# A change to a kernel

A Trainium2 kernel in raw Bass. Each change is traced through the code before it is run; then its result is given, and at the end why.

## The inputs

From the reference program:

~~~python
kernel_name = 'mk_gnn_preln_d4_gnn_r8_3448a7'
~~~

The reference program's inputs, by name, type and shape:

~~~text
x: float32 [12500, 16]
src: int32 [412500]
dst: int32 [412500]
edge_attr_16: float32 [412500, 16]
edge_attr_6: float32 [412500, 6]
edge_attr_8: float32 [412500, 8]
edge_type_90: int32 [412500]
edge_weight: float32 [412500]
node_vec1: float32 [12500, 1]
L0_gnn_weight: float32 [16]
L0_gnn_self_loop_weight: float32 []
L1_gnn_W_msg_tp: float32 [16, 8, 16]
L1_gnn_W_msg_lin: float32 [16, 16]
L1_gnn_W_upd_tp: float32 [16, 16, 16]
L1_gnn_W_upd_lin: float32 [16, 16]
L2_gnn_Ws: float32 [16, 16]
L2_gnn_Wa: float32 [1, 48]
L2_gnn_weight: float32 [30, 16, 16]
L2_gnn_w_comp: float32 [90, 30]
L3_gnn_kW1: float32 [6, 128]
L3_gnn_kb1: float32 [128]
L3_gnn_kW2: float32 [128, 128]
L3_gnn_kb2: float32 [128]
L3_gnn_kW3: float32 [128, 256]
L3_gnn_kb3: float32 [256]
L3_gnn_root_W: float32 [4, 16, 16]
L3_gnn_root_b: float32 [4, 16]
~~~

## The kernel

This version passes the check below. Parts that the changes do not touch are left out, as marked.

~~~python
from contextlib import ExitStack, contextmanager
import numpy as np
import concourse.bass as bass
from concourse import mybir
F32 = mybir.dt.float32
I32 = mybir.dt.int32
BF16 = mybir.dt.bfloat16
F16 = mybir.dt.float16
F8 = mybir.dt.float8e4
ALU = mybir.AluOpType
ACT = mybir.ActivationFunctionType
AX = mybir.AxisListType.X
P = 128
N = 12500
E = 412500
D = 16
NQ = -(-N // P)
NP_ = P * NQ
C = 12
G = 4
GROUPS = C // G
HALVES = 2
RING = 4
T = -(-E // (P * C * HALVES)) * C * HALVES
EP = P * T
TURNS = T // (C * HALVES)
DD = D * D
CHUNKS = T // C
CE = C * P
CW = C + 1
TURN_GROUPS = HALVES * GROUPS
GE = G * P
RELS = 90
BASES = 30
KDIM = 128
EDIM = 6
EDGE8 = 8
DEPTH = 4
LN_EPS = 1e-5
OWNERS = P // D
RANGE = NP_ // OWNERS
BANK = 4
RCOLS = RANGE // BANK
# ... lines 44 to 49 stand in the diff
HOT_IS = 2.0 ** -5
ADDED = 8
HOT = C - ADDED
BLOCKS = -(-NQ // 8)
class Chain:
    def __init__(self, eng, sem, base=0):
        self.eng, self.sem, self.base, self.n = eng, sem, base, 0
    def step(self, ins):
        ins.then_inc(self.sem, 1)
        self.n += 1
        self.eng.wait_ge(self.sem, self.base + self.n)
def unique(nc, name):
    return f"{name}_{nc.next_id()}"
@contextmanager
def phase(nc, *names):
    sems = [nc.alloc_semaphore(unique(nc, n)) for n in names]
    with nc.Block() as block:
        yield (block, *sems)
    nc.clear_and_free_semaphores(sems)
    nc.all_engine_barrier()
# ... lines 70 to 72 left out
def bcast(ap, axis, n):
    v = ap.unsqueeze(axis)
    return v.broadcast_to([n if k == axis else s for k, s in enumerate(v.shape)])
def build(nc, a, out):
    with ExitStack() as ctx:
        def sb(name, shape, dt=F32, where=ctx):
            return where.enter_context(nc.sbuf_tensor(unique(nc, name), shape, dt))
        def ps(name, shape, where, dt=F32):
            return where.enter_context(nc.psum_tensor(unique(nc, name), shape, dt))
        def dram(name, shape, dt=F32):
            return nc.dram_tensor(name, shape, dt).ap()
        table16 = dram("table16", (NP_, D))
        table32 = dram("table32", (NP_, 2 * D))
        sums16 = dram("sums16", (EP + P, D))
        sums32 = dram("sums32", (EP + P, 2 * D))
        scattered = dram("scattered", (NP_, D))
        added = [dram(f"added{y}", (NP_ + P, D)) for y in range(ADDED)]
        place_row = dram("place_row", (EP + 2 * CE,))
        range_row = dram("range_row", (EP + 2 * CE,), F16)
# ... lines 92 to 97 stand in the diff
        agg = sb("agg", [P, NQ * 2 * D])
        tmp = sb("tmp", [P, NQ * D])
        rows = sb("rows", [P, NQ * 2 * D])
        x3, h3, tmp3 = (v[:, :].rearrange("p (q f) -> p q f", f=D) for v in (x, h, tmp))
# ... lines 102 to 117 left out
        lanes = sb("lanes", [P, KT])
# ... lines 119 to 123 left out
        fold_rel = sb("fold_rel", [P, D + 1])
        zero_b = sb("zero_b", [P, 512], BF16)
        w_scale = sb("w_scale", [P, D])
        slw = sb("slw", [P, 1])
        w_msg = sb("w_msg", [P, D])
# ... lines 129 to 134 stand in the diff
        b2 = sb("b2", [KDIM, 1])
        root_b = sb("root_b", [P, DEPTH, D])
        bd_lin = sb("bd_lin", [P, P])
        bd_out = sb("bd_out", [P, P])
        bd_root = sb("bd_root", [P, DEPTH, P])
        bd_upd = sb("bd_upd", [P, 8, DD])
        places = ctx.enter_context(ExitStack())
        srange = sb("srange", [P, T], where=places)
        splace = sb("splace", [P, T], where=places)
        SB = dict(locals())
# ... lines 145 to 178 left out
def constants(nc, a, SB):
# ... lines 180 to 208 left out
    with ExitStack() as ctx:
        ii = ctx.enter_context(nc.sbuf_tensor(unique(nc, "iota_i32"), [P, RANGE], I32))
        with phase(nc, "zeroed", "loaded", "iota_made", "dve_step") as (block, zeroed, loaded, iota_made, dve_step):
            @block.gpsimd
            def _(pool):
                pool.iota(ii[:, :], pattern=[[1, RANGE]], base=0, channel_multiplier=0).then_inc(iota_made, 1)
                pool.wait_ge(dve_step, 3)
                pool.iota(ii[:, 0:1], pattern=[[0, 1]], base=0, channel_multiplier=1).then_inc(iota_made, 1)
            @block.sync
            def _(sp):
                for dst, src in loads:
                    sp.dma_start(dst, src).then_inc(loaded, 16)
                sp.wait_ge(zeroed, 5)
                for dst, src in blocks:
                    sp.dma_start(dst, src).then_inc(loaded, 16)
                for sums, w in ((g("sums16"), D), (g("sums32"), 2 * D)):
                    sp.dma_start(sums[EP:EP + P, :], g("rows")[:, 0:w]).then_inc(loaded, 16)
                sp.wait_ge(loaded, 16 * (len(loads) + len(blocks) + 2))
# ... lines 227 to 249 left out
    c.step(dve.scalar_tensor_tensor(out=rest, in0=whole, scalar=-float(base), in1=key, op0=ALU.mult, op1=ALU.add))
    c.step(dve.tensor_scalar(t_f, rest, 0.0, None, ALU.is_lt))
    c.step(dve.tensor_tensor(whole, whole, t_f, ALU.subtract))
    c.step(dve.scalar_tensor_tensor(out=rest, in0=t_f, scalar=float(base), in1=rest, op0=ALU.mult, op1=ALU.add))
    c.step(dve.tensor_scalar(t_f, rest, float(base), None, ALU.is_ge))
    c.step(dve.tensor_tensor(whole, whole, t_f, ALU.add))
    c.step(dve.scalar_tensor_tensor(out=rest, in0=t_f, scalar=-float(base), in1=rest, op0=ALU.mult, op1=ALU.add))
def destinations(nc, a, SB):
    contw, joins = SB["contw"], SB["joins"]
    with ExitStack() as ctx:
# ... lines 260 to 269 left out
        with phase(nc, "loaded", "diag_made", "row_made", "falls_made", "total_made", "dve_step") as (
                block, loaded, diag_made, row_made, falls_made, total_made, dve_step):
            @block.sync
            def _(sp):
                sp.dma_start(ti[:, :], a["dst"]).then_inc(loaded, 16)
            @block.tensor
            def _(pe):
                pe.wait_ge(diag_made, 1)
                pe.matmul(first_row[:, :], ones[:, :], diag[:, :], start=True, stop=True).then_inc(row_made, 1)
                pe.wait_ge(falls_made, 1)
                pe.matmul(total[:, :], ones[:, :], small[:, 6:7], start=True, stop=True).then_inc(total_made, 1)
            @block.vector
            def _(dve):
# ... lines 283 to 293 left out
                dve.tensor_copy(small[:, 0:1], tf[:, T - 1:T]).then_inc(diag_made, 1)
# ... lines 295 to 322 left out
            def _(sp):
                sp.dma_start(ti[:, :], a["src"]).then_inc(loaded, 16)
            @block.vector
            def _(dve):
                c = Chain(dve, dve_step)
                dve.wait_ge(loaded, 16)
                c.step(dve.tensor_copy(tf[:, :], ti[:, :]))
                split_index(dve, c, tf[:, :], RANGE, SB["srange"][:, :], SB["splace"][:, :], ti[:, :], tmp[:, :])
def source_rows(nc, a, SB):
    with ExitStack() as ctx:
        def sb(name, shape, dt):
            return ctx.enter_context(nc.sbuf_tensor(unique(nc, name), shape, dt))
# ... lines 335 to 338 left out
        with phase(nc, "loaded", "types_in", "types_made", "made", "stored", "dve_step") as (block, loaded, types_in, types_made, made, stored, dve_step):
            @block.sync
            def _(sp):
                sp.dma_start(ti[:, :], a["src_row"]).then_inc(loaded, 16)
                sp.dma_start(types_i[:, :], a["edge_type_90"].rearrange("(p t) -> p t", p=P)).then_inc(types_in, 16)
                sp.wait_ge(types_made, 1)
                sp.dma_start(SB["type_row"].rearrange("(p t) -> p t", p=P), types16[:, :]).then_inc(stored, 16)
                sp.wait_ge(made, 1)
                for row, v in ((SB["place_row"], key), (SB["range_row"], range16)):
                    sp.dma_start(row[0:EP].rearrange("(p t) -> p t", p=P), v[:, :]).then_inc(stored, 16)
                    sp.dma_start(row[EP:EP + 2 * CE].rearrange("(p t) -> p t", p=P), v[:, 0:2 * C]).then_inc(stored, 16)
                sp.wait_ge(stored, 80)
            @block.vector
            def _(dve):
                c = Chain(dve, dve_step)
                dve.wait_ge(loaded, 16)
                c.step(dve.tensor_copy(key[:, :], ti[:, :]))
                dve.wait_ge(types_in, 16)
                dve.tensor_copy(types16[:, :], types_i[:, :]).then_inc(types_made, 1)
                split_index(dve, c, key[:, :], RANGE, own[:, :], key[:, :], ti[:, :], tf[:, :])
                c.step(dve.tensor_scalar(key[:, :], key[:, :], PLACE_SHIFT, None, ALU.add))
                dve.tensor_copy(range16[:, :], own[:, :]).then_inc(made, 1)
def relation_weights(nc, a, SB):
    with ExitStack() as ctx:
# ... lines 363 to 367 left out
        wa = ctx.enter_context(nc.sbuf_tensor(unique(nc, "wa"), [D, 3], F32))
        war = ctx.enter_context(nc.sbuf_tensor(unique(nc, "wa_rep"), [D, 3, P], F32))
        p_rel = ctx.enter_context(nc.psum_tensor(unique(nc, "p_rel"), [RELS, DD], F32))
        wsr = ctx.enter_context(nc.sbuf_tensor(unique(nc, "ws_rep"), [D, OWNERS, D], F32))
        p_vec = ctx.enter_context(nc.psum_tensor(unique(nc, "p_vec"), [P, 3 * D], F32))
        p_col = ctx.enter_context(nc.psum_tensor(unique(nc, "p_col"), [P, 1], F32))
        with phase(nc, "loaded", "rep_made", "pe_done", "copied", "stored", "reloaded", "dve_step") as (
                block, loaded, rep_made, pe_done, copied, stored, reloaded, dve_step):
            @block.sync
            def _(sp):
                sp.dma_start(basis[:, :, :], a["rel_basis"]).then_inc(loaded, 16)
                sp.dma_start(comp[:, :], a["rel_comp"]).then_inc(loaded, 16)
                sp.dma_start(ws[:, :], a["L2_gnn_Ws"]).then_inc(loaded, 16)
                sp.dma_start(wa[:, :], a["wa_cols"]).then_inc(loaded, 16)
                sp.wait_ge(copied, 1)
                sp.dma_start(SB["rel_flat"].rearrange("(i r o) -> r i o", i=D, r=RELS), made[:, :, :]).then_inc(stored, 16)
                sp.wait_ge(stored, 16)
                sp.dma_start(back[:, :, :], SB["rel_flat"].rearrange("(r i o) -> r i o", r=RELS, i=D)).then_inc(reloaded, 16)
            @block.tensor
            def _(pe):
                pe.wait_ge(loaded, 64)
                pe.wait_ge(rep_made, 2)
                pe.matmul(p_rel[:, :], comp[:, :], basis[:, :, :].rearrange("b i o -> b (i o)"), start=True, stop=True)
                for k in range(3):
                    pe.matmul(p_vec[:, k * D:(k + 1) * D], war[:, k, :], ws[:, :], start=True, stop=True)
                mm = pe.matmul(p_col[:, :], wsr[:, :, :].rearrange("d o f -> d (o f)"), wa[:, 0:1], start=True, stop=True)
                mm.then_inc(pe_done, 1)
            @block.vector
            def _(dve):
                dve.wait_ge(loaded, 64)
                dve.tensor_copy(war[:, :, :], bcast(wa[:, :], 2, P)).then_inc(rep_made, 1)
                dve.tensor_copy(wsr[:, :, :], bcast(ws[:, :], 1, OWNERS)).then_inc(rep_made, 1)
# ... lines 400 to 428 left out
        def _(act):
            act.wait_ge(var_made, 1)
            act.activation(root, var, ACT.Sqrt).then_inc(root_made, 1)
# ... lines 432 to 434 left out
        def _(sp):
            sp.dma_start(table.rearrange("(p q) f -> p (q f)", p=P), rows[:, :]).then_inc(stored, 16)
            sp.wait_ge(stored, 16)
# ... lines 438 to 458 left out
def gather_chunk(pool, dst, width, table, idx, done, tiles=C):
    for j in range(tiles):
        pool.indirect_dma_start(
            out=dst[:, j * width:(j + 1) * width], out_offset=None, in_=table,
            in_offset=bass.IndirectOffsetOnAxis(ap=idx[:, j:j + 1], axis=0)).then_inc(done, 16)
def edge_pass(nc, a, SB, kind, table):
# ... lines 465 to 467 left out
    FW = D + 1 if kind == "relational" else D
    fold = SB["fold_rel"] if kind == "relational" else SB["fold"]
    XH = -(-X // 4)
    XC = X * P // max(XH, 1)
# ... lines 472 to 477 left out
    sums_v = sums[0:EP, :].rearrange("(p t) f -> p (t f)", p=P)
    contw = SB["contw"]
    tail = SB["agg"]
    with ExitStack() as ctx:
        def sb(name, shape, dt=F32):
            return ctx.enter_context(nc.sbuf_tensor(unique(nc, name), shape, dt))
        def ps(name, shape):
            return ctx.enter_context(nc.psum_tensor(unique(nc, name), shape, F32))
        src_at = sb("src_at", [P, T], I32)
# ... lines 487 to 492 left out
        if X:
            tparts = sb("tparts", [P, PIECES, KT, P], BF16)
# ... lines 495 to 502 left out
        if kind == "weighted":
            weights = sb("weights", [P, T])
# ... lines 505 to 515 left out
        if kind == "relational":
            types = sb("types", [RELS, HALVES, CE], F16)
            onehot = sb("onehot", [RELS, HALVES, CE], BF16)
            attr = sb("attr", [P, HALVES, C * D])
            eprod = sb("eprod", [P, C * D])
# ... lines 521 to 527 stand in the diff
            h2 = sb("h2", [KDIM, 2, GE])
            wcopy = sb("wcopy", [P, GROUPS, G * DD])
        names = ["weights_in", "first_in", "src_in", "idx_made", "got_in0", "got_in1", "got_in2", "got_in3",
                 "got_used0", "got_used1", "got_used2", "got_used3", "attr_in0", "attr_in1",
                 "attr_used0", "attr_used1", "w_made", "w_used", "h1_made", "h1_ready", "h2_made", "h2_ready",
                 "hot_made", "hot_used", "out_made", "stored0", "stored1", "dve_step", "run_cleared", "turn_open", "fetch_open",
# ... lines 534 to 536 left out
        with phase(nc, *names) as (block, *sems):
            S = dict(zip(names, sems))
            got_in, got_used = ([S[f"{n}{r}"] for r in range(RING)] for n in ("got_in", "got_used"))
            attr_in, attr_used, stored, place_in, range_in = (
                [S[f"{n}0"], S[f"{n}1"]] for n in ("attr_in", "attr_used", "stored", "place_in", "range_in"))
            kept_out = [S[f"kept{n}"] for n in range(GROUPS)]
            w_landed = [S[f"w_in{n}"] for n in range(HALVES * GROUPS)]
            w_made, w_used, dve_step, out_made = S["w_made"], S["w_used"], S["dve_step"], S["out_made"]
            @block.sync
            def _(sp):
                def load_whole():
# ... lines 548 to 550 left out
                    for s in range(PIECES):
                        sp.dma_start(whole[s * LAST:(s + 1) * LAST, KT - 1, :].rearrange("r (o f) -> r o f", o=OWNERS),
                                     table_v[(KT - 1) * P:RANGE, :, :]).then_inc(S["whole_in"], 16)
                def load(k, r, q, at):
                    i, b = q * (RING // HALVES) + r // HALVES, r % HALVES
                    first = at is not None and at < HALVES
                    if not first:
                        if kind in ("relational", "kernel_net"):
                            sp.wait_ge(attr_used[b], i)
                    if kind == "relational":
# ... lines 561 to 567 stand in the diff
                                sp.wait_ge(w_used, k * 2 - (1 if g < GROUPS - 1 else 0))
                            sp.dma_start(w_in[:, b, g, :], SB["kept"][b][bass.ds(i * GROUPS + g, 1), :, :].rearrange("k p w -> (k p) w")).then_inc(w_landed[b * GROUPS + g], 16)
                    if X and (at is None or at + AHEAD < CHUNKS):
                        sp.wait_ge(S["places_hot"], k + AHEAD)
                        sp.wait_ge(S["picked_made"], k + AHEAD)
# ... lines 573 to 579 left out
                def keep(k, b, i):
                    for g in range(GROUPS):
                        sp.wait_ge(S["w_copied"], k * GROUPS + g + 3)
                        sp.dma_start(SB["kept"][b][bass.ds(i * GROUPS + g, 1), :, :].rearrange("k p w -> (k p) w"),
                                     wcopy[:, g, :]).then_inc(kept_out[g], 16)
                def load_places(k, b):
                    sp.dma_start(place_b[:, b, :], SB["place_row"][bass.ds(k * CE + J0 * P, XE)].partition_broadcast(P)).then_inc(place_in[b], 16)
                def load_ranges(k, b):
                    sp.dma_start(range_b[:, b, :], SB["range_row"][bass.ds(k * CE + J0 * P, XE)].partition_broadcast(P)).then_inc(range_in[b], 16)
                def store(k, b):
                    sp.wait_ge(out_made, k + 1)
                    sp.dma_start(sums_v[:, bass.ts(k, C * F)], outb[:, b, :, :].rearrange("p j f -> p (j f)")).then_inc(stored[b], 16)
                sp.dma_start(src_at[:, 0:EARLY * C], a["src"][:, 0:EARLY * C]).then_inc(S["first_in"], 16)
                sp.dma_start(src_at[:, EARLY * C:T], a["src"][:, EARLY * C:T]).then_inc(S["src_in"], 16)
# ... lines 594 to 614 left out
            def _(pool):
                def chunk(k, r, q, at):
                    if at is None or at >= RING:
                        if kind == "kernel_kept":
                            pool.wait_ge(S["rows_made"], k - RING + 1)
                        else:
                            pool.wait_ge(got_used[r], q)
                    pool.wait_ge(S["idx_made"], k + 1)
                    pool.sem_inc(S["turn_open"], 1)
                    gather_chunk(pool, got[:, r, :], W, table, idx[:, r, :], got_in[r], J0)
                rounds(pool, chunk)
            @block.tensor
            def _(pe):
                def in_place_sums(b, shares):
                    for q in shares:
                        for t in SHARES[q]:
                            for s in range(PIECES if t < KT - 1 else 1):
                                for h in range(XH):
                                    mm = pe.matmul(in_place[b][:, h, :], tparts[:, s, t, :], place_hot[:, b, t, h * XC:(h + 1) * XC],
                                                   start=(t == 0 and s == 0), stop=(t == KT - 1))
                        if q == GROUPS - 1:
                            mm.then_inc(S["in_place_made"], 1)
                def in_row_sums(k, b, at=None):
# ... lines 638 to 643 left out
                    for j in range(X):
                        mm = pe.matmul(in_row[b][:, j * FW:(j + 1) * FW], picked[:, j * P:(j + 1) * P], fold[:, :], start=True, stop=True)
                    mm.then_inc(S["in_row_made"], 1)
# ... lines 647 to 667 left out
                if kind == "weighted":
                    pe.matmul(hist[:, :], SB["zero_b"][:, 0:P], SB["zero_b"][:, 0:NQ], start=True, stop=False, skip_group_check=True)
                    def weighted_chunk(k, b, at):
                        fetch_ahead(k, b, at)
                        pe.wait_ge(S["hot_made"], k + 1)
                        for j in range(C):
                            mm = pe.matmul(hist[:, :], ohp[:, b, j, :], ohq[:, b, j, :], start=False, stop=False, skip_group_check=True)
                        mm.then_inc(S["hot_used"], 1)
                    whole_turns(weighted_chunk)
                    return
                def matrices(s, s2, weights, moving_parts):
                    pe.wait_ge(S["w_copied"] if kind == "kernel_net" else w_used, s + 1)
                    for j in range(G):
                        for m, moving in enumerate(moving_parts):
                            mm = pe.matmul(wmat[s2][:, j * DD:(j + 1) * DD], weights[:, j * P:(j + 1) * P], moving,
                                           start=(m == 0), stop=(m == len(moving_parts) - 1))
                    mm.then_inc(w_made, 1)
                if kind == "relational":
                    def relational_chunk(k, b, at):
                        pe.wait_ge(S["hot_made"], k + 1)
                        more = at is None or at + 1 < CHUNKS
                        for g in range(GROUPS):
                            if g == 0 and more:
                                pe.wait_ge(S["places_hot"], k + 2)
                            matrices(k * GROUPS + g, (b * GROUPS + g) % 2, onehot[:, b, g * GE:(g + 1) * GE],
                                     [SB["wrel"][:, m, :] for m in range(PIECES)])
# ... lines 694 to 697 left out
                    whole_turns(relational_chunk)
                    return
                if kind == "kernel_kept":
                    whole_turns(fetch_ahead)
                    return
# ... lines 703 to 711 stand in the diff
                    pe.wait_ge(S["h2_ready"], i * TURN_GROUPS + n + 1)
                    pe.matmul(h2p[n % 2][:, :], SB["k2"][:, :], h1[:, n % 2, :], start=True, stop=True).then_inc(S["h2_made"], 1)
                def layer3(i, n):
                    pe.wait_ge(S["h2_ready"], i * TURN_GROUPS + n + 3)
                    matrices(i * TURN_GROUPS + n, n % 2, h2[:, n % 2, :], [SB["k3"][:, :]])
# ... lines 717 to 728 left out
            def _(act):
                if kind == "kernel_net":
                    def gelu1(i, n):
                        act.wait_ge(S["h1_made"], i * TURN_GROUPS + n + 1)
                        act.wait_ge(S["h2_made"], i * TURN_GROUPS + n + 1)
                        act.activation(h1[:, n % 2, :], h1p[n % 2][:, :], ACT.Gelu_apprx_tanh, bias=SB["b1"][:, 0:1]).then_inc(S["h1_ready"], 1)
# ... lines 735 to 750 left out
                def spread_mask(k, b, first):
                    if not first:
                        act.wait_ge(S["scanned"], k - 1)
                    act.activation(mask[:, b, :, :], bcast(contw[:, bass.ts(k, CW)], 1, F), ACT.Copy).then_inc(S["mask_made"], 1)
                def turn_out(k, b, i, first):
# ... lines 756 to 758 left out
                    act.activation(outb[:, b, :, :].rearrange("p j f -> p f j"), run[:, b, :, 1:CW], ACT.Copy).then_inc(out_made, 1)
                def rows_over(k, b, r, q, first):
# ... lines 761 to 763 left out
                    act.activation(rows_p[b], got[:, r, 0:J0 * W], ACT.Copy).then_inc(S["rows_made"], 1)
# ... lines 765 to 790 left out
                if kind == "weighted":
                    act.dma_start(SB["starts"][0:EP, :].rearrange("(p n t) f -> p n (t f)", p=P, n=CHUNKS),
                                  bcast(SB["zero_b"][:, 0:2 * C * D].bitcast(F32), 1, CHUNKS)).then_inc(S["cleared"], 16)
# ... lines 794 to 807 left out
            def _(dve):
# ... lines 809 to 818 left out
                def hot_relations(k, i, b, at):
                    dve.wait_ge(attr_in[b], (i + 1) * 32)
# ... lines 821 to 832 left out
                def next_idx(k, r, q, at):
                    if at is None or at >= RING:
                        dve.wait_ge(got_in[r], q * (16 * J0))
                    dve.tensor_copy(idx[:, r, :], src_at[:, bass.ts(k, C)]).then_inc(S["idx_made"], 1)
# ... lines 837 to 907 left out
                def matrix_chunk(k, r, q, at):
# ... lines 909 to 922 left out
                    def product(g):
                        s2 = (b * GROUPS + g) % 2
                        if kind == "kernel_net":
# ... lines 926 to 930 left out
                            dve.tensor_tensor(wcopy[:, g, :].rearrange("p (j d) -> p j d", j=G), wmat[s2][:, :].rearrange("p (j d) -> p j d", j=G),
                                              bcast(SB["b3"][:, :], 1, G), ALU.add).then_inc(S["w_copied"], 1)
# ... lines 933 to 937 left out
                        dve.tensor_tensor(
                            prod[:, s2, :].rearrange("p (j o i) -> p j o i", j=G, o=D),
                            w.rearrange("p (j o i) -> p j o i", j=G, o=D),
                            bcast(rows_v[:, g * G:(g + 1) * G, 0:D], 2, D), ALU.mult).then_inc(w_used, 1)
# ... lines 942 to 978 left out
                def split_table():
                    dve.wait_ge(S["whole_in"], 16 * (KT - 1 + PIECES))
# ... lines 981 to 1018 left out
            def _(pe):
                pe.wait_ge(scanned, 1)
                pe.matmul(off[:, :], SB["upper"][:, :], incl[:, NQ - 1:NQ], start=True, stop=True).then_inc(offset, 1)
# ... lines 1022 to 1040 left out
def collect(nc, SB, sums, F, depth=None):
    agg, h, tmp = SB["agg"], SB["h"], SB["tmp"]
    with ExitStack() as ctx:
# ... lines 1044 to 1048 left out
        with phase(nc, "carried", "fix_in", "fix_made", "fix_out", "all_in", "turned_p", "turned_s", "mapped", "taken") as (
                block, carried, fix_in, fix_made, fix_out, all_in, turned_p, turned_s, mapped, taken):
            @block.tensor
            def _(pe):
                pe.matmul(carry, SB["joins"][:, :], agg[:, 0:F], start=True, stop=True).then_inc(carried, 1)
                if depth is None:
                    return
                for n in range(BLOCKS):
                    c0, places, w = blockwise(n)
                    if n >= 2:
                        pe.wait_ge(taken, n - 1)
                    pe.transpose(pt[n % 2][0:w, :], h[:, c0:c0 + w], SB["ident"][:, :]).then_inc(turned_p, 1)
                    pe.wait_ge(turned_s, n + 1)
                    pe.matmul(pz[n % 2][:, 0:w], hT[0:w, n % 2, :], SB["bd_root"][0:w, depth, 0:w], start=True, stop=True).then_inc(mapped, 1)
            @block.vector
            def _(dve):
# ... lines 1065 to 1069 left out
                for n in range(BLOCKS):
# ... lines 1071 to 1076 left out
                    dve.tensor_tensor(tmp[:, c0:c0 + w].rearrange("p (q f) -> p q f", f=D), pz[n % 2][:, 0:w].rearrange("p (q f) -> p q f", f=D),
                                      bcast(SB["root_b"][:, depth, :], 1, places), ALU.add).then_inc(taken, 1)
            @block.gpsimd
            def _(pool):
                at = bass.IndirectOffsetOnAxis(ap=SB["fix_at"][:, 0:1], axis=0)
# ... lines 1082 to 1085 left out
                for q in range(NQ):
                    pool.indirect_dma_start(
                        out=agg[:, q * F:(q + 1) * F], out_offset=None, in_=sums,
                        in_offset=bass.IndirectOffsetOnAxis(ap=SB["node_at"][:, q:q + 1], axis=0)).then_inc(all_in, 16)
                pool.wait_ge(all_in, 16 * NQ)
def node_update_0(nc, SB):
    x, h, h3, tmp, tmp3 = SB["x"], SB["h"], SB["h3"], SB["tmp"], SB["tmp3"]
    agg3 = SB["agg"][:, 0:NQ * D].rearrange("p (q f) -> p q f", f=D)
    with phase(nc, "dve_step") as (block, dve_step):
        @block.vector
        def _(dve):
            c = Chain(dve, dve_step)
            c.step(dve.tensor_tensor(tmp3, agg3, bcast(SB["w_scale"][:, :], 1, NQ), ALU.mult))
            c.step(dve.scalar_tensor_tensor(out=tmp[:, :], in0=h[:, :], scalar=SB["slw"][:, 0:1], in1=tmp[:, :], op0=ALU.mult, op1=ALU.add))
            c.step(dve.tensor_tensor(tmp[:, :], tmp[:, :], h[:, :], ALU.add))
# ... lines 1101 to 1112 stand in the diff
                    pool.indirect_dma_start(
                        out=SB["starts"], out_offset=bass.IndirectOffsetOnAxis(ap=SB["first_at"][:, q:q + 1], axis=0),
                        in_=SB["h"][:, q * D:(q + 1) * D], in_offset=None).then_inc(placed, 16)
                pool.wait_ge(at_in, 16)
                pool.indirect_dma_start(
                    out=SB["head"][:, :], out_offset=None, in_=table,
                    in_offset=bass.IndirectOffsetOnAxis(ap=head_at[:, 0:1], axis=0)).then_inc(head_in, 16)
                pool.wait_ge(placed, 16 * NQ)
                pool.wait_ge(head_in, 16)
def rows_unsorted(nc, a, SB, table):
    starts_v = SB["starts"][0:EP, :].rearrange("(p t) f -> p (t f)", p=P)
    parts_v = table.rearrange("(o r) f -> r o f", o=OWNERS)
    dst_flat = a["dst_row"].rearrange("p t -> (p t)")
    FOURS = T // G
    with ExitStack() as ctx:
        def sb(name, shape, dt=F32):
            return ctx.enter_context(nc.sbuf_tensor(unique(nc, name), shape, dt))
        whole = sb("table_whole", [P, KT, P])
        parts = sb("table_cuts", [P, PIECES, KT, P], BF16)
        key_i = sb("key_i", [P, GE], I32)
        key = sb("key", [P, GE])
        own = sb("own", [P, GE])
        place = sb("place", [P, GE])
        t_f = sb("t_f", [P, GE])
        t_i = sb("t_i", [P, GE], I32)
        hot = sb("hot", [P, KT, GE], BF16)
        picked = sb("picked", [P, GE])
        found = sb("found", [P, G * D])
        in_place = ctx.enter_context(nc.psum_tensor(unique(nc, "in_place"), [P, GE], F32))
        in_row = ctx.enter_context(nc.psum_tensor(unique(nc, "in_row"), [P, 512], F32))
        with phase(nc, "zeroed", "table_in", "key_in", "hot_made", "placed", "picked_made", "rows_made", "found_made", "stored", "dve_step") as (
                block, zeroed, table_in, key_in, hot_made, placed, picked_made, rows_made, found_made, stored, dve_step):
# ... lines 1145 to 1149 left out
            def _(sp):
                def turn(k, first):
                    if not first:
                        sp.wait_ge(hot_made, k)
                    sp.dma_start(key_i[:, :], dst_flat[bass.ts(k, GE)].partition_broadcast(P)).then_inc(key_in, 16)
                    sp.wait_ge(found_made, k + 1)
                    sp.dma_start(starts_v[:, bass.ts(k, G * D)], found[:, :]).then_inc(stored, 16)
# ... lines 1157 to 1164 left out
            def _(pe):
                def turn(k, first):
                    pe.wait_ge(hot_made, k + 1)
                    for t in range(KT):
                        for s in range(PIECES):
                            mm = pe.matmul(in_place[:, :], parts[:, s, t, :], hot[:, t, :],
                                           start=(t == 0 and s == 0), stop=(t == KT - 1 and s == PIECES - 1))
                    mm.then_inc(placed, 1)
                    pe.wait_ge(picked_made, k + 1)
                    for j in range(G):
                        mm = pe.matmul(in_row[:, j * D:(j + 1) * D], picked[:, j * P:(j + 1) * P], SB["fold"][:, 0:D], start=True, stop=True)
                    mm.then_inc(rows_made, 1)
# ... lines 1177 to 1179 left out
            def _(dve):
                def turn(k, first):
# ... lines 1182 to 1186 left out
                        ins = dve.tensor_scalar(hot[:, t, :], place[:, :], SB["lanes"][:, t:t + 1], None, ALU.is_equal)
                    ins.then_inc(hot_made, 1)
                    dve.wait_ge(placed, k + 1)
# ... lines 1190 to 1206 left out
def edge_pass_scatter(nc, a, SB):
    SPLITS = 3
    clear_added(nc, SB)
    with ExitStack() as late:
        result = SB["rows"][:, 0:RANGE]
        ctx = late.enter_context(ExitStack())
        def sb(name, shape, dt=F32):
            return ctx.enter_context(nc.sbuf_tensor(unique(nc, name), shape, dt))
        contw = SB["contw"]
        starts_v = SB["starts"][0:EP, :].rearrange("(p t) f -> p (t f)", p=P)
        attr = sb("attr", [P, HALVES, CE])
# ... lines 1218 to 1230 left out
        before = agg_b[:, HALVES * ADDED * P:(HALVES + 1) * ADDED * P].rearrange("p (y q) -> p y q", y=ADDED)
# ... lines 1232 to 1244 left out
        with ExitStack() as pctx:
            acc = [pctx.enter_context(nc.psum_tensor(unique(nc, f"acc{k}"), [P, 512], F32)) for k in range(BANK)]
            xrep = [pctx.enter_context(nc.psum_tensor(unique(nc, f"xrep{k}"), [P, GE], F32)) for k in range(2)]
            msg = pctx.enter_context(nc.psum_tensor(unique(nc, "msg"), [P, 512], F32))
# ... lines 1249 to 1251 left out
            with phase(nc, *names) as (block, *sems):
                S = dict(zip(names, sems))
                attr_in, st_in, src_in = ([S[f"{n}0"], S[f"{n}1"]] for n in ("attr_in", "st_in", "src_in"))
# ... lines 1255 to 1265 left out
                def _(sp):
                    def load(k, b, i, at):
                        if at is None or at >= HALVES:
                            sp.wait_ge(S["turned"], k - 1)
                        sp.dma_start(st[:, b, :], starts_v[:, bass.ts(k, C * D)]).then_inc(st_in[b], 16)
                        if at is None or at >= HALVES:
                            sp.wait_ge(S["outer_made"], (k - 1) * GROUPS)
                        sp.dma_start(attr[:, b, :], bcast(a["edge_attr_8"][:, bass.ts(k, CE)], 0, D)).then_inc(attr_in[b], 16)
                        if at is None or at >= HALVES:
                            sp.wait_ge(S["same_made"], k - 1)
                        sp.dma_start(src_b[:, b, :], src_flat[bass.ds(k * CE + HOT * P, ADDED * P)].partition_broadcast(P)).then_inc(src_in[b], 16)
# ... lines 1277 to 1295 left out
                def _(pe):
                    for k in range(BANK):
                        pe.matmul(acc[k][:, 0:RCOLS], SB["zero_b"][:, 0:P], SB["zero_b"][:, 0:RCOLS], start=True, stop=False, skip_group_check=True)
                    def repeat_rows(k, b, g, at):
# ... lines 1300 to 1303 left out
                        for j in range(G):
                            x_j = rows_r[:, b, g * G + j, :, :].rearrange("p f j -> p (f j)")
                            mm = pe.transpose(xrep[(b * GROUPS + g) % 2][:, j * P:(j + 1) * P], x_j, SB["ident"][:, :])
                        mm.then_inc(S["xrep_made"], 1)
                    def messages(k, b, g, at):
# ... lines 1309 to 1311 left out
                        for j in range(G):
                            t = g * G + j
                            mm = pe.matmul(msg[:, t * D:(t + 1) * D], outer[:, (b * GROUPS + g) % 2, j * P:(j + 1) * P], SB["w_msg"][:, :], start=True, stop=True)
                        mm.then_inc(S["msg_made"], 1)
                    def scatter(k, b, j):
# ... lines 1317 to 1319 left out
                        for s in range(SPLITS):
                            for c in range(BANK):
                                mm = pe.matmul(acc[c][:, 0:RCOLS], spread[:, b, j, s, :], hot[:, b, j, c * RCOLS:(c + 1) * RCOLS],
# ... lines 1323 to 1325 left out
                    def sum_same(k, b, at):
# ... lines 1327 to 1329 left out
                        for y in range(ADDED):
                            mm = pe.matmul(summed_v[:, y, :, :], same[:, b, y, :], parts_v[:, b, :, HOT + y, :], start=True, stop=True)
# ... lines 1332 to 1383 left out
                def _(dve):
# ... lines 1385 to 1405 left out
                    def cut(k, b, c, at):
# ... lines 1407 to 1415 left out
                        dve.sem_inc(S["cut"], 1)
# ... lines 1417 to 1499 left out
        def _(dve):
            dve.memset(zeros[:, 0:NQ * D], 0.0).then_inc(zeroed, 1)
        @block.sync
        def _(sp):
            sp.wait_ge(zeroed, 1)
            for y, table in enumerate(SB["added"]):
                sp.dma_start(table[0:NP_, :].rearrange("(p q) f -> p (q f)", p=P), zeros[:, 0:NQ * D]).then_inc(stored, 16)
                sp.dma_start(table[NP_:NP_ + P, :], zeros[:, 0:D]).then_inc(stored, 16)
            sp.wait_ge(stored, 16 * 2 * ADDED)
# ... lines 1509 to 1513 left out
        def _(sp):
            for y in range(ADDED):
                if y >= 2:
                    sp.wait_ge(taken, y - 1)
                sp.dma_start(halves[y % 2], SB["added"][y][0:NP_, :].rearrange("(p q) f -> p (q f)", p=P)).then_inc(table_in[y % 2], 16)
        @block.vector
        def _(dve):
            for y in range(ADDED):
                dve.wait_ge(table_in[y % 2], 16 * (y // 2 + 1))
                if y >= 1:
                    dve.wait_ge(taken, y)
                dve.tensor_tensor(agg, agg, halves[y % 2], ALU.add).then_inc(taken, 1)
# ... lines 1526 to 1533 left out
            def _(pe):
                with when(pe, SB, only_unsorted):
                    for n in range(pieces):
                        w = min(P, RANGE - n * P)
                        if n >= 2:
                            pe.wait_ge(turned_s, n - 1)
                        pe.transpose(tp[n % 2][0:w, :], result[:, n * P:n * P + w], SB["ident"][:, :]).then_inc(turned_p, 1)
            @block.vector
            def _(dve):
                with when(dve, SB, only_unsorted):
                    for n in range(pieces):
                        w = min(P, RANGE - n * P)
                        dve.wait_ge(turned_p, n + 1)
                        dve.tensor_copy(turned[0:w, n, :], tp[n % 2][0:w, :]).then_inc(turned_s, 1)
            @block.sync
            def _(sp):
                with when(sp, SB, only_unsorted):
                    for n in range(pieces):
                        w = min(P, RANGE - n * P)
                        sp.wait_ge(turned_s, n + 1)
                        sp.dma_start(out_v[n * P:n * P + w, :, :], turned[0:w, n, :].rearrange("r (o f) -> r o f", o=OWNERS)).then_inc(stored, 16)
                    sp.wait_ge(stored, 16 * pieces)
                    sp.dma_start(agg3, SB["scattered"].rearrange("(p q) f -> p q f", p=P)).then_inc(loaded, 16)
                    sp.wait_ge(loaded, 16)
def sum_unsorted(nc, a, SB, sums, F):
    SPLITS = 3
    HOTS = 8
# ... lines 1561 to 1563 left out
    with ExitStack() as ctx:
        def sb(name, shape, dt=F32):
            return ctx.enter_context(nc.sbuf_tensor(unique(nc, name), shape, dt))
# ... lines 1567 to 1580 left out
        acc = [ctx.enter_context(nc.psum_tensor(unique(nc, f"acc{k}"), [P, 512], F32)) for k in range(BANK)]
        tp = [ctx.enter_context(nc.psum_tensor(unique(nc, f"tp{k}"), [P, 512], F32)) for k in range(2)]
        with phase(nc, "loaded", "spread_made", "hot_made", "hot_used", "dve_step", "summed", "turned_p", "turned_s", "stored", "back") as (
# ... lines 1584 to 1610 left out
            def _(pe):
                def part_sums(part):
                    def scatter(k, first):
                        pe.wait_ge(spread_made, part * CHUNKS + k + 1)
                        for j in range(C):
                            pe.wait_ge(hot_made, (part * CHUNKS + k) * C + j + 1)
                            for s in range(SPLITS):
                                for c in range(BANK):
                                    mm = pe.matmul(acc[c][:, 0:RCOLS], spread[:, j, s, :], hot[:, j % HOTS, c * RCOLS:(c + 1) * RCOLS],
# ... lines 1620 to 1681 left out
def node_update_1(nc, SB):
# ... lines 1683 to 1686 left out
    with ExitStack() as ctx:
        aggT = ctx.enter_context(nc.sbuf_tensor(unique(nc, "aggT"), [P, 2, P], F32))
        linT = ctx.enter_context(nc.sbuf_tensor(unique(nc, "linT"), [P, 2, P], F32))
# ... lines 1690 to 1695 left out
        pm = [ctx.enter_context(nc.psum_tensor(unique(nc, f"upm{k}"), [P, 4 * DD], F32)) for k in range(2)]
        with phase(nc, "turned", "turn_taken", "mapped", "map_taken", "w_made", "w_used", "reduced", "silu_made",
# ... lines 1698 to 1701 left out
            def _(pe):
# ... lines 1703 to 1710 left out
                for n in range(BLOCKS):
# ... lines 1712 to 1715 left out
                    for q in range(places):
                        mm = pe.matmul(pm[q // 4][:, (q % 4) * DD:(q % 4 + 1) * DD], linT[0:w, n % 2, :], SB["bd_upd"][0:w, q, :], start=True, stop=True)
# ... lines 1718 to 1727 left out
            def _(act):
                for n in range(BLOCKS):
                    c0, places, w = blockwise(n)
                    act.wait_ge(reduced, n + 1)
                    if n >= 2:
                        act.wait_ge(back, n - 1)
                    act.activation(us[:, n % 2, 0:w], u[:, n % 2, 0:w], ACT.Silu, scale=norm_upd).then_inc(silu_made, 1)
# ... lines 1735 to 1773 left out
        def _(dve):
            c = Chain(dve, dve_step)
            c.step(dve.tensor_copy(rows3[:, :, 0:D], h3))
            c.step(dve.memset(rows3[:, :, D:2 * D], 0.0))
            c.step(dve.tensor_tensor(tmp3, h3, bcast(wvec[:, 0:D], 1, NQ), ALU.mult))
            c.step(dve.tensor_reduce(stat[:, 0, :], tmp3, AX, ALU.add))
            c.step(dve.tensor_copy(rows3[:, :, D:D + 1].rearrange("p q f -> p (q f)"), stat[:, 0, :]))
            c.step(dve.tensor_tensor(tmp3, h3, bcast(wvec[:, 2 * D:3 * D], 1, NQ), ALU.mult))
            c.step(dve.tensor_reduce(stat[:, 1, :], tmp3, AX, ALU.add))
# ... lines 1783 to 1787 left out
        def _(dve):
            c = Chain(dve, dve_step)
            c.step(dve.tensor_tensor(tmp3, agg3[:, :, 0:D], bcast(SB["stat"][:, 1, :], 2, D), ALU.mult))
            c.step(dve.tensor_tensor(tmp3, tmp3, agg3[:, :, D:2 * D], ALU.add))
            c.step(dve.tensor_tensor(x3, x3, tmp3, ALU.add))
# ... lines 1793 to 1797 left out
        def _(dve):
            for n in range(2):
                qs, cols = slice(n * HALF, (n + 1) * HALF), slice(n * HALF * D, (n + 1) * HALF * D)
                dve.tensor_tensor(agg[:, cols].rearrange("p (q f) -> p q f", f=D), agg[:, cols].rearrange("p (q f) -> p q f", f=D),
                                  bcast(SB["inv_deg"][:, qs], 2, D), ALU.mult).then_inc(scaled, 1)
                dve.wait_ge(scaled, n + 1)
                dve.tensor_tensor(tmp[:, cols], tmp[:, cols], agg[:, cols], ALU.add).then_inc(summed, 1)
        @block.scalar
        def _(act):
            for n in range(2):
                cols = slice(n * HALF * D, (n + 1) * HALF * D)
                act.wait_ge(summed, n + 1)
                act.activation(h[:, cols], tmp[:, cols], ACT.Gelu_apprx_tanh).then_inc(made, 1)
        @block.sync
        def _(sp):
            if table is None:
                return
            for n in range(2):
                cols = slice(n * HALF * D, (n + 1) * HALF * D)
                sp.wait_ge(made, n + 1)
                sp.dma_start(table.rearrange("(p q) f -> p (q f)", p=P)[:, cols], h[:, cols]).then_inc(stored, 16)
            sp.wait_ge(stored, 32)
def finish(nc, SB, out):
    x, h, tmp = SB["x"], SB["h"], SB["tmp"]
    full = N // NQ
    left = N - full * NQ
    with phase(nc, "made", "stored") as (block, made, stored):
        @block.vector
        def _(dve):
            dve.tensor_tensor(tmp[:, :], x[:, :], h[:, :], ALU.add).then_inc(made, 1)
        @block.sync
        def _(sp):
            sp.wait_ge(made, 1)
            sp.dma_start(out[0:full * NQ, :].rearrange("(p q) f -> p (q f)", q=NQ), tmp[0:full, :]).then_inc(stored, 16)
            sp.dma_start(out[full * NQ:N, :].rearrange("(a q) f -> a (q f)", a=1), tmp[full:full + 1, 0:left * D]).then_inc(stored, 16)
            sp.wait_ge(stored, 32)
def layout(inputs):
# ... lines 1835 to 1840 left out
    def lanes():
        rows = np.arange(P)[:, None] + P * np.arange(KT)[None, :]
        rows[:, KT - 1] = np.where(np.arange(P) < PIECES * LAST, (KT - 1) * P + np.arange(P) % LAST, -1)
        return rows.astype(np.float32)
# ... lines 1845 to 1891 left out
~~~

## The check

Each version is built for the chip and then run in the instruction-level simulator with its race detector on. The run must end, and the outputs must be finite and agree with the reference within bounds. A version can fail by a data race, a semaphore race, a deadlock, NaN or inf, wrong values, a read of memory that it has not written, or a refusal by the build. The simulator fills memory that was never written with NaN and refuses most reads of bytes that still belong to an earlier tile.

## Change 1, to the kernel above

~~~diff
--- before.py
+++ after.py
@@ -44,6 +44,7 @@
 KT = -(-RANGE // P)
 PIECES = 3
 LAST = RANGE - (KT - 1) * P
+STACK = PIECES * PIECES * EDIM
 SHARES = tuple(tuple(range(g * KT // GROUPS, (g + 1) * KT // GROUPS)) for g in range(GROUPS))
 PLACE_SHIFT = 2.0 ** -12
 HOT_SLOPE = 2.0 ** 22
@@ -92,6 +93,7 @@
         starts = dram("starts", (EP + NP_, D))
         rel_flat = dram("rel_flat", (D * RELS * D,))
         type_row = dram("type_row", (EP,), F16)
+        attr_parts = dram("attr_parts", (PIECES, EDIM, EP), BF16)
         kept = [dram(f"kept{b}", (TURNS * GROUPS, P, G * DD)) for b in range(HALVES)]
         x = sb("x", [P, NQ * D])
         h = sb("h", [P, NQ * D])
@@ -129,6 +131,7 @@
         wrel = sb("wrel", [RELS, PIECES, DD], BF16)
         wvec = sb("wvec", [P, 3 * D])
         k1 = sb("k1", [EDIM, KDIM])
+        k1_stack = sb("k1_stack", [STACK, KDIM], BF16)
         k2 = sb("k2", [KDIM, KDIM])
         k3 = sb("k3", [KDIM, DD])
         b1 = sb("b1", [KDIM, 1])
@@ -521,7 +524,7 @@
             esum = sb("esum", [P, C])
             emix = sb("emix", [P, C])
         if kind == "kernel_net":
-            attr = sb("attr", [EDIM, HALVES, CE])
+            attr = sb("attr", [STACK, HALVES, CE], BF16)
             h1p = [ps(f"h1p{k}", [P, GE]) for k in range(2)]
             h2p = [ps(f"h2p{k}", [P, GE]) for k in range(2)]
             h1 = sb("h1", [KDIM, 2, GE])
@@ -561,7 +564,9 @@
                         sp.dma_start(attr[:, b, :], a["edge_attr_16"][:, bass.ts(k, C * D)]).then_inc(attr_in[b], 16)
                         sp.dma_start(types[:, b, :], SB["type_row"][bass.ts(k, CE)].partition_broadcast(RELS)).then_inc(attr_in[b], 16)
                     if kind == "kernel_net":
-                        sp.dma_start(attr[:, b, :], a["edge_attr_6"][:, bass.ts(k, CE)]).then_inc(attr_in[b], 16)
+                        for s in range(PIECES):
+                            n = s * PIECES * EDIM
+                            sp.dma_start(attr[n:n + PIECES * EDIM, b, :], bcast(SB["attr_parts"][s, :, bass.ts(k, CE)], 0, PIECES)).then_inc(attr_in[b], 16)
                     if kind == "kernel_kept":
                         for g in range(GROUPS):
                             if not first:
@@ -703,9 +708,9 @@
                 def layer1(i, n):
                     b, g = divmod(n, GROUPS)
                     if g == 0:
-                        pe.wait_ge(attr_in[b], (i + 1) * 16)
+                        pe.wait_ge(attr_in[b], (i + 1) * (16 * PIECES))
                     pe.wait_ge(S["h1_ready"], i * TURN_GROUPS + n + 1)
-                    mm = pe.matmul(h1p[n % 2][:, :], SB["k1"][:, :], attr[:, b, g * GE:(g + 1) * GE], start=True, stop=True)
+                    mm = pe.matmul(h1p[n % 2][:, :], SB["k1_stack"][:, :], attr[:, b, g * GE:(g + 1) * GE], start=True, stop=True)
                     mm.then_inc(S["h1_made"], 1)
                 def layer2(i, n):
                     pe.wait_ge(S["h1_ready"], i * TURN_GROUPS + n + 3)
@@ -1101,12 +1106,60 @@
             c.step(dve.tensor_scalar(tmp[:, :], tmp[:, :], 0.0, 1.0, ALU.max, ALU.min))
             c.step(dve.tensor_tensor(x[:, :], x[:, :], tmp[:, :], ALU.add))
 def first_rows(nc, a, SB, table):
+    def lanes(row):
+        return row.rearrange("(p t) -> p t", p=P)
     with ExitStack() as ctx:
         head_at = ctx.enter_context(nc.sbuf_tensor(unique(nc, "head_at"), [P, C], I32))
-        with phase(nc, "at_in", "head_in", "placed") as (block, at_in, head_in, placed):
+        left = ctx.enter_context(nc.sbuf_tensor(unique(nc, "attr_left"), [P, HALVES, T], F32))
+        cut = ctx.enter_context(nc.sbuf_tensor(unique(nc, "attr_cut"), [P, HALVES, PIECES, T], BF16))
+        k1_left = ctx.enter_context(nc.sbuf_tensor(unique(nc, "k1_left"), [EDIM, KDIM], F32))
+        k1_cut = ctx.enter_context(nc.sbuf_tensor(unique(nc, "k1_cut"), [EDIM, PIECES, KDIM], BF16))
+        with phase(nc, "at_in", "head_in", "placed", "left_in", "cut_made", "rest_made", "k1_made", "k1_stacked", "dve_step", "cut_out0", "cut_out1") as (
+                block, at_in, head_in, placed, left_in, cut_made, rest_made, k1_made, k1_stacked, dve_step, *cut_out):
             @block.sync
             def _(sp):
                 sp.dma_start(head_at[:, :], a["dst"][:, 0:C]).then_inc(at_in, 16)
+                for d in range(HALVES):
+                    sp.dma_start(left[:, d, :], lanes(a["edge_attr_6"][d, :])).then_inc(left_in, 16)
+                for d in range(EDIM):
+                    b = d % HALVES
+                    sp.wait_ge(cut_made, PIECES * (d + 1))
+                    for s in range(PIECES):
+                        sp.dma_start(lanes(SB["attr_parts"][s, d, :]), cut[:, b, s, :]).then_inc(cut_out[b], 16)
+                    if d + HALVES < EDIM:
+                        sp.dma_start(left[:, b, :], lanes(a["edge_attr_6"][d + HALVES, :])).then_inc(left_in, 16)
+                sp.wait_ge(k1_made, 1)
+                for s in range(PIECES):
+                    for w in range(PIECES):
+                        n = (s * PIECES + w) * EDIM
+                        sp.dma_start(SB["k1_stack"][n:n + EDIM, :], k1_cut[:, w, :]).then_inc(k1_stacked, 16)
+                for b in range(HALVES):
+                    sp.wait_ge(cut_out[b], 16 * PIECES * EDIM // HALVES)
+                sp.wait_ge(k1_stacked, 16 * PIECES * PIECES)
+            @block.scalar
+            def _(act):
+                for d in range(EDIM):
+                    b = d % HALVES
+                    act.wait_ge(left_in, 16 * (d + 1))
+                    if d >= HALVES:
+                        act.wait_ge(cut_out[b], 16 * PIECES * (d // HALVES))
+                    for s in range(PIECES):
+                        if s:
+                            act.wait_ge(rest_made, (PIECES - 1) * d + s)
+                        act.activation(cut[:, b, s, :], left[:, b, :], ACT.Copy).then_inc(cut_made, 1)
+            @block.vector
+            def _(dve):
+                c = Chain(dve, dve_step)
+                c.step(dve.tensor_copy(k1_left[:, :], SB["k1"][:, :]))
+                for w in range(PIECES - 1):
+                    c.step(dve.tensor_copy(k1_cut[:, w, :], k1_left[:, :]))
+                    c.step(dve.tensor_tensor(k1_left[:, :], k1_left[:, :], k1_cut[:, w, :], ALU.subtract))
+                dve.tensor_copy(k1_cut[:, PIECES - 1, :], k1_left[:, :]).then_inc(k1_made, 1)
+                for d in range(EDIM):
+                    b = d % HALVES
+                    for s in range(PIECES - 1):
+                        dve.wait_ge(cut_made, PIECES * d + s + 1)
+                        dve.tensor_tensor(left[:, b, :], left[:, b, :], cut[:, b, s, :], ALU.subtract).then_inc(rest_made, 1)
             @block.gpsimd
             def _(pool):
                 for q in range(NQ):
~~~

### Trace

1. The hunks in order.
 - Constants: `STACK = PIECES * PIECES * EDIM` = 54.
 - DRAM: `attr_parts` [3, 6, EP] in BF16.
 - SBUF: `k1_stack` [54, 128] in BF16.
 - `edge_pass`: the kernel_net `attr` goes from [6, 2, CE] F32 to [54, 2, CE] BF16.
 - `load`: three broadcast DMAs per chunk on `attr_in[b]` replace one.
 - `layer1`: the wait is now 48 per turn, and the stationary operand is `k1_stack`.
 - `first_rows`: new tiles `left`, `cut`, `k1_left`, `k1_cut`; semaphores `left_in`, `cut_made`, `rest_made`, `k1_made`, `k1_stacked`, `dve_step`, `cut_out0/1`; new work on sync, scalar and vector.

2. Sizes. T = 135·24 = 3240, EP = 414720, CE = 1536, CHUNKS = 270, and 270·1536 = 414720. Thus `attr_parts[s, :, bass.ts(k, CE)]` ends exactly at EP for k = 269. `lanes` views EP as [128, 3240], matching `left[:, d, :]` and `cut[:, b, s, :]`. The width of `edge_attr_6` is set in left-out lines of `layout`; the old reads reach EP, which agrees with this view. Per partition, `left` takes 25920 bytes and `cut` 38880, released when `first_rows` ends. The full SBUF total cannot be formed from the printed lines. The edge pass's `attr` shrinks from 12288 to 6144 bytes.

3. Does the stack pair the right rows? For piece s, `n = s * 18`, and the source [3, 6, CE] fills rows 18s + 6w + d with part s of dimension d. `k1_stack` rows start at (3s + w)·6 and hold `k1_cut[:, w, :]`. Row 18s + 6w + d therefore multiplies attribute piece s by weight piece w. The contraction over 54 rows gives all nine products, and three BF16 pieces carry about 24 significant bits. The [3, 6, CE] source into an [18, CE] destination has the same form as `bcast(a["edge_attr_8"][:, bass.ts(k, CE)], 0, D)` into [128, CE], whose flattened counts agree likewise. Values and operands are sound: both matmul inputs are BF16, the output is F32 in one 2 KiB bank.

4. `attr_in[b]`: turn i = 0 adds 3·16 = 48, and PE waits `(i + 1) * (16 * PIECES)` = 48. At i = 1 the load first waits `attr_used[b]` ≥ 1, so the first 48 has been met before any increment towards 96. At the last turn, i = 134, the wait is 6480 = 135·48. Each wait needs every DMA issued so far on that semaphore, so no partial mixture can meet it.

5. The cut loop. For d = 0, scalar writes `cut[:, 0, 0, :]` and raises `cut_made` to 1. Vector waits `PIECES * d + s + 1` = 1, subtracts, and raises `rest_made` to 1. Scalar for s = 1 waits 1, raises `cut_made` to 2; vector waits 2, raises `rest_made` to 2; scalar for s = 2 waits 2 and raises `cut_made` to 3. At d = 5 the waits are `rest_made` 11 and 12 and `cut_made` 16 and 17; sync waits 18. There is no cycle, and vector's second subtract follows its first through scalar.

6. Buffer reuse. Sync refills `left[:, 0, :]` with d = 2 after `cut_made` ≥ 3; scalar's last read is then complete and both vector subtracts precede it. Scalar at d = 2 rewrites `cut[:, 0, ...]` after `cut_out[0]` ≥ 48, the whole of d = 0's three stores. At d = 4 it waits 96, again everything then issued on that semaphore. The closing waits are 16·3·6/2 = 144 for each b, which match.

7. The weight cut. `c.step` orders the copy from `k1`, two piece copies and two subtracts; the third copy raises `k1_made` to 1. Sync issues nine stores of [6, 128] and waits 144 at the end. `k1_stack` is thus written within `first_rows`. The order of the calls stands in left-out lines, as does the load of `k1`.

8. `left_in` remains. Sync issues, with nothing between them, d = 0 into `left[:, 0, :]` and d = 1 into `left[:, 1, :]`, both `.then_inc(left_in, 16)`. Scalar waits `act.wait_ge(left_in, 16 * (d + 1))`, so 16 at d = 0 with two DMAs in flight and 32 possible increments. Does one queue settle which comes first? The Trainium skill's DMA page says completion is not FIFO per issuing engine, and that two DMAs in flight sharing a semaphore can meet a wait before the earlier one has landed. With 128 partitions each DMA spreads over 16 engines, each posting +1. Sixteen can be ten from the first DMA and six from the second, or all from the second.

9. Does any other wait close it? Before scalar's first ACTIVATE there is only this wait; for d < 2 the `cut_out` wait is skipped. The sync wait on `cut_made` comes after both loads and depends on scalar itself. So `left[:, 0, :]` may be read before its own DMA has ended. In the middle, d = 2 is issued after `cut_made` ≥ 3 while d = 1 may still be in flight, and the wait for 32 can be met by increments of d = 0 and d = 2. Only the last wait, 96, counts every load. `cut_out` is split by b and `left_in` is not, so the ambiguity persists through the loop.

10. Weighing. Arithmetic, counts and slot reuse hold, but the wait at 16 on `left_in` can be satisfied by different increments. That is a semaphore race, present on the first trip whatever the actual arrival order. The unordered read of `left` is its consequence, a data race that would be named second. The forecast is a semaphore race, reported at `left_in`.

Verdict before the run: it fails with a semaphore race (chance of passing: 9 in 100).

### Result

The version failed with a semaphore race.

~~~text
SemaphoreRace: Activation (I-4487) waits for semaphore $103 left_in_4429 >= 16, which can be met by SP (I-4441) (incremented it to 16) and also by SP (I-4442) (incremented it to 32): on hardware the wait may pass after either.
~~~

## Trying a fix

Steps 8 and 9 of the trace found this fault: I-4441 and I-4442 are the two opening SP loads into `left[:, 0, :]` and `left[:, 1, :]`, and I-4487 is scalar's first wait, at 16. The repair tried counts each half of `left` on its own semaphore, as `cut_out` does.

~~~diff
--- before.py
+++ after.py
@@ -1115,11 +1115,12 @@
         k1_left = ctx.enter_context(nc.sbuf_tensor(unique(nc, "k1_left"), [EDIM, KDIM], F32))
         k1_cut = ctx.enter_context(nc.sbuf_tensor(unique(nc, "k1_cut"), [EDIM, PIECES, KDIM], BF16))
-        with phase(nc, "at_in", "head_in", "placed", "left_in", "cut_made", "rest_made", "k1_made", "k1_stacked", "dve_step", "cut_out0", "cut_out1") as (
-                block, at_in, head_in, placed, left_in, cut_made, rest_made, k1_made, k1_stacked, dve_step, *cut_out):
+        with phase(nc, "at_in", "head_in", "placed", "left_in0", "left_in1", "cut_made", "rest_made", "k1_made", "k1_stacked", "dve_step", "cut_out0", "cut_out1") as (
+                block, at_in, head_in, placed, left_in0, left_in1, cut_made, rest_made, k1_made, k1_stacked, dve_step, *cut_out):
+            left_in = (left_in0, left_in1)
             @block.sync
             def _(sp):
                 sp.dma_start(head_at[:, :], a["dst"][:, 0:C]).then_inc(at_in, 16)
                 for d in range(HALVES):
-                    sp.dma_start(left[:, d, :], lanes(a["edge_attr_6"][d, :])).then_inc(left_in, 16)
+                    sp.dma_start(left[:, d, :], lanes(a["edge_attr_6"][d, :])).then_inc(left_in[d], 16)
                 for d in range(EDIM):
                     b = d % HALVES
@@ -1128,5 +1129,5 @@
                         sp.dma_start(lanes(SB["attr_parts"][s, d, :]), cut[:, b, s, :]).then_inc(cut_out[b], 16)
                     if d + HALVES < EDIM:
-                        sp.dma_start(left[:, b, :], lanes(a["edge_attr_6"][d + HALVES, :])).then_inc(left_in, 16)
+                        sp.dma_start(left[:, b, :], lanes(a["edge_attr_6"][d + HALVES, :])).then_inc(left_in[b], 16)
                 sp.wait_ge(k1_made, 1)
                 for s in range(PIECES):
@@ -1141,5 +1142,5 @@
                 for d in range(EDIM):
                     b = d % HALVES
-                    act.wait_ge(left_in, 16 * (d + 1))
+                    act.wait_ge(left_in[b], 16 * (d // HALVES + 1))
                     if d >= HALVES:
                         act.wait_ge(cut_out[b], 16 * PIECES * (d // HALVES))
~~~

Each half now receives three loads, and scalar waits for 16, 32 and 48 on that half. Every refill follows `cut_made` from the preceding use, hence follows the wait for the earlier load, so no wait has two possible sources. One more semaphore is allocated and freed with the phase. The risk left is a fault that the first one hid, in the weight stack, in `attr_in` or in left-out lines; the printed counts there agree. Chance of passing: 86 in 100.

The patched version passed the check.

The run confirms the per-slot counts: the patched version passed in the simulator and was not run on a chip. The patch cures the fault and adds no order beyond what the waits need. Both opening loads still go out together, and a refill of one half may still be in flight beside the other half. It gives up one further semaphore for the phase. No other printed place needs mending.

## Why change 1 failed

The rule is that a wait must not be reachable by increments of a DMA that it does not mean to count, unless those are ordered after the wait or after the increments that it counts. The message states the two outcomes, and the Trainium skill's DMA page gives the reason: a DMA's 16 is a sum of increments from engines that finish independently.

Before the change nothing had to protect these lines: `first_rows` had neither `left` nor its loads.

On a chip the first ACTIVATE could read parts of `left[:, 0, :]` not yet written; that harm was not run.

The trace in hindsight. The forecast was right. Step 8 decided it, and step 9 correctly showed that no other wait orders the two loads and that only the wait for 96 counts every load.

Recounted and found to hold: 54 stacked rows, 48 per turn and 6480 at the last on `attr_in[b]`, 18 on `cut_made`, 144 at the close on each `cut_out` and on `k1_stacked`.

Steps 2 and 7 left the SBUF total, the width of `edge_attr_6`, the load of `k1` and the order of calls to left-out lines; the patched version keeps all of these and passes in the simulator.

To carry over. When a change prefetches into two slots, check, for each wait on a semaphore that both slots share, that the increments of every DMA which the wait does not count are ordered after the wait or after the increments that it counts; here the stores had one semaphore per slot and the loads did not.
